# A change to a kernel

A Trainium2 kernel in raw Bass. Each change is traced through the code before it is run; then its result is given, and at the end why.

## The inputs

From the reference program:

~~~python
kernel_name = 'mk_adj_resnorm_d4_adj_r2_5c4e47'
~~~

The reference program's inputs, by name, type and shape:

~~~text
x: float32 [32, 256, 384]
adj: float32 [32, 256, 256]
L0_gnn_Wq: float32 [384, 384]
L0_gnn_bq: float32 [384]
L0_gnn_Wk: float32 [384, 384]
L0_gnn_bk: float32 [384]
L0_gnn_Wv: float32 [384, 384]
L0_gnn_bv: float32 [384]
L0_gnn_beta: float32 []
L1_gnn_Wq: float32 [384, 384]
L1_gnn_Wk: float32 [384, 384]
L1_gnn_Wv: float32 [384, 384]
L1_gnn_bv: float32 [384]
L1_gnn_Wo: float32 [384, 384]
L1_gnn_bo: float32 [384]
L2_gnn_Wl: float32 [2, 384, 384]
L2_gnn_bl: float32 [2, 384]
L2_gnn_Ws: float32 [2, 384, 384]
L2_gnn_bs: float32 [2, 384]
L2_gnn_Wr: float32 [2, 384, 384]
L2_gnn_br: float32 [2, 384]
L2_gnn_ln_w: float32 [2, 384]
L2_gnn_ln_b: float32 [2, 384]
L3_gnn_Wq: float32 [384, 384]
L3_gnn_Wk: float32 [384, 384]
L3_gnn_Wv: float32 [384, 384]
L3_gnn_bv: float32 [384]
L3_gnn_Wo: float32 [384, 384]
L3_gnn_bo: float32 [384]
~~~

## The kernel

This version passes the check below. Parts that the changes do not touch are left out, as marked.

~~~python
from contextlib import ExitStack
import concourse.bass as bass
from concourse import mybir
P = 128
B, N, D, H = 32, 256, 384, 12
HD = D // H
GP = 2
PAIRS = B // GP
QT = N // P
T = GP * QT
TOK = GP * N
KC = D // P
J = P // HD
NH = GP * H
GROUPS = H // J
NPT = 8
NPB = 3
NSH = 3
SUBS = 2
UNITS = GP * SUBS
MASKED = 9.0e15
FMAX = 3.4e38
LN_EPS, L2_LN_EPS, L2_SUM_EPS = 1e-5, 1e-12, 1e-10
RSQRT_MAGIC = float(0x5F3759DF)
NEWTON = 3
ALU = mybir.AluOpType
ACT = mybir.ActivationFunctionType
F32 = mybir.dt.float32
F32R = mybir.dt.float32r
I32 = mybir.dt.int32
AX = mybir.AxisListType
ESTIMATE = 3
BEGUN = 2 * QT + ESTIMATE
LAG_T, LAG_PV = 2, 4
NAT, ONT = 4, 9
OUT, SUM, ESTIMATED, APPLY = 0, 1, 4, 7
KEEP_RES, KEEP_EDGE = 4, 2
FOLDS = 4
FOLDED = N // 4
PROJ_AT = {0: (0, 1), 1: (2,), 2: (3, 4), 3: (5,), 4: (6,), 5: (7,), 6: (8,), 8: (9,), 10: (10,)}
PROJ_USES = 3 * KC + QT
K_USE, Q_USE, V_USE = KC, 2 * KC, 3 * KC
HEADS_USE = {False: (3, 4, 5), True: (5, 8, 11)}
END_USE = {False: (6, 7), True: (12, 13, 15, 16, 18, 19)}
ATT_USES = {False: 5, True: 9}
class Sem:
    def __init__(self, handle, credit):
        self.h, self.credit, self.base, self.per = handle, credit, credit, 0
    def at(self, unit, k):
        i, per_iteration, n = unit
        return i * (per_iteration * self.per) + (self.base + n * self.per + k)
def graph(i, n):
    return (i, GP, n)
def of_parity(i, n):
    return (i, 1, n // GP)
def stage_unit(i, u):
    return (i, UNITS, u)
def wait_apart(eng, s, value):
    eng.wait_ge(s.h, value)
    eng.nop(nofuse=True)
class Norm:
    def __init__(self, sb, name):
        self.stats, self.mv = sb(name + "stats", [P, QT, 6]), sb(name + "mv", [P, QT, 2])
        self.var, self.half = sb(name + "var", [P, QT]), sb(name + "half", [P, QT], I32)
        self.rstd = sb(name + "rstd", [P, QT])
class Layer:
    def __init__(self, n):
        self.n = n
        self.attn = n != 2
        self.proj = n in (1, 3)
        if n == 0:
            self.mats = ["L0_gnn_Wk", "L0_gnn_Wq", "L0_gnn_Wv"]
            self.scale = HD ** -0.5
        elif n == 2:
            self.mats = [f"L2_gnn_{m}{s}" for s in range(SUBS) for m in ("Wl", "Ws", "Wr")]
            self.scale = D ** -0.5
        else:
            self.mats = [f"L{n}_gnn_{m}" for m in ("Wk", "Wq", "Wv", "Wo")]
            self.scale = D ** -0.5
        if self.proj:
            self.steps = 3 + BEGUN
        elif self.attn:
            self.steps = 1 + QT + BEGUN
        else:
            self.first_steps = QT + BEGUN
            self.sum_steps = self.first_steps + 3 * QT
            self.steps = self.sum_steps + BEGUN
        self.n_bias = {0: 4, 1: 2, 2: 10, 3: 2}[n]
    def alloc(self, sb):
        n = f"L{self.n}_"
        self.x, self.res = sb(n + "x", [P, T, D]), sb(n + "res", [P, T, D])
        self.adj = sb(n + "adj", [P, T, N])
        self.y = sb(n + "y", [P, T, D])
        self.stage = sb(n + "stage", [P, 2, KC, D])
        self.w_hi = sb(n + "w_hi", [P, len(self.mats), KC, D], F32R)
        self.w_lo = sb(n + "w_lo", [P, len(self.mats), KC, D], F32R)
        self.xT = sb(n + "xT", [P, 2, KC, N], F32R)
        self.norms = [Norm(sb, f"{n}{name}") for name in (("out_", "sub_") if n == "L2_" else ("out_",))]
        self.tmp = sb(n + "tmp", [P, QT])
        if self.attn:
            self.edge = sb(n + "edge", [P, T, N])
            self.negmax, self.total = sb(n + "negmax", [P, NH, QT]), sb(n + "total", [P, NH, QT])
            self.rz = sb(n + "rz", [P, NH, QT])
            self.probs = sb(n + "probs", [P, NPB, QT, N])
            self.kq_parts = sb(n + "kq_parts", [P, 4, KC, N], F32R)
            self.kq_stack = sb(n + "kq_stack", [3 * HD, GP, J, 2, KC, N], F32R)
            self.v = sb(n + "v", [P, T, D])
            self.v_bias = sb(n + "v_bias", [P, D])
            self.shifted = sb(n + "shifted", [P, NSH, QT, N])
            self.pT = sb(n + "pT", [P, NPT, QT, N])
            self.oT = sb(n + "oT", [P, GROUPS, N])
            self.o = sb(n + "o", [P, QT, D])
            if self.proj:
                self.absmax = sb(n + "absmax", [P, NH, QT])
                self.fold = sb(n + "fold", [P, QT, N // 2])
                self.folded = sb(n + "folded", [P, FOLDS, QT, FOLDED])
                self.onT = sb(n + "onT", [P, QT, 2, KC, P], F32R)
                self.o_bias = sb(n + "o_bias", [P, D])
            else:
                self.neg_beta = sb(n + "neg_beta", [P, 1])
                self.kq_bias = sb(n + "kq_bias", [P, 2, KC])
        else:
            self.h = sb(n + "h", [P, T, D])
            self.hp = sb(n + "hp", [P, 3, T, D])
            self.rows = sb(n + "rows", [P, SUBS, 5, D])
            self.e, self.delta = sb(n + "e", [P, QT, N]), sb(n + "delta", [P, QT, N])
            self.dT = sb(n + "dT", [P, 6, P])
            self.rowmax, self.negmax = sb(n + "rowmax", [P, QT]), sb(n + "negmax", [P, QT])
            self.total, self.dsum = sb(n + "total", [P, QT]), sb(n + "dsum", [P, QT])
            self.diag, self.rdel = sb(n + "diag", [P, T]), sb(n + "rdel", [P, T])
            self.scr = sb(n + "scr", [P, P])
            self.c = sb(n + "c", [P, QT, D])
    def bias_loads(self, w):
        n = f"L{self.n}_gnn_"
        def row(name):
            return w[name].rearrange("(a d) -> a d", a=1).broadcast_to([P, D])
        if self.n == 0:
            yield self.neg_beta[:], w[n + "beta"].rearrange("(a d) -> a d", a=1).broadcast_to([P, 1])
            yield self.v_bias[:], row(n + "bv")
            for kq, name in enumerate(("bk", "bq")):
                yield self.kq_bias[:, kq, :], w[n + name]
        elif self.n == 2:
            for s in range(SUBS):
                for m, name in enumerate(("bl", "bs", "br", "ln_w", "ln_b")):
                    yield self.rows[:, s, m, :], w[n + name][s:s + 1, :].broadcast_to([P, D])
        else:
            yield self.v_bias[:], row(n + "bv")
            yield self.o_bias[:], row(n + "bo")
PRODUCTS = ((0, 0), (0, 1), (0, 2), (1, 0), (1, 2), (1, 1))
EDGES_AT = 4
def halves(eng, half):
    half(-1, 1, False, False, True)
    half(0, 0, False, True, True)
    half(0, 1, True, True, True)
    with eng.Fori(1, PAIRS - 1) as i:
        half(i, 0, True, True, True)
        half(i, 1, True, True, True)
    half(PAIRS - 1, 0, True, True, True)
    half(PAIRS - 1, 1, True, True, False)
    half(PAIRS, 0, True, False, False)
    half(PAIRS, 1, False, False, False)
def units(eng, unit):
    def pair(i, before, last):
        order = [(0, 1), (1, 0), (0, 2), (1, 1)]
        hurried = 1 if isinstance(i, int) and i == 0 else None
        if isinstance(i, int) and i == PAIRS - 1:
            order.remove((0, 2))
            order += [None]
            hurried = 2
        for u, this in enumerate(order, 1):
            unit(i, u, this, before, last, u == hurried, u - 1 == hurried)
            before, last = this, before
    unit(0, 0, (0, 0), None, None, False, False)
    pair(0, (0, 0), None)
    with eng.Fori(1, PAIRS - 1) as i:
        pair(i, (1, -1), (0, 0))
    pair(PAIRS - 1, (1, -1), (0, 0))
    unit(PAIRS, 1, None, None, (1, -1), False, False)
def first_unit(i, n):
    if isinstance(i, int) and GP * i + n == 0:
        return (0, UNITS, 0)
    return (i, UNITS, SUBS * n - 1)
def is_graph(i, n):
    return not isinstance(i, int) or 0 <= GP * i + n < B
def head_at(i, b, s, lag, prev, cur):
    if s >= lag:
        return (b, s - lag) if cur else None
    return (b - 1, s - lag + H) if prev else None
def head_ahead(i, b, s, cur, nxt):
    if s < H - 1:
        return (b, s + 1) if cur else None
    return (b + 1, 0) if nxt else None
def build(nc, x_in, adj_in, w, out):
    ctx = ExitStack()
    with ctx:
        def sb(name, shape, dt=F32):
            return ctx.enter_context(nc.sbuf_tensor(name, shape, dt))
        sems = []
        def sem(name, credit=0):
            sems.append(Sem(ctx.enter_context(nc.semaphore(name)), credit))
            return sems[-1]
        def bank(name):
            return ctx.enter_context(nc.psum_tensor(name, [P, 512], F32))
        proj_ps = [bank(f"proj{r}") for r in range(2)]
        att_ps = [bank(f"att{r}") for r in range(2)]
        sc_ps = [bank(f"scores{r}") for r in range(2)]
        pt_ps = [bank(f"probsT{r}") for r in range(2)]
        ident = sb("ident", [P, P])
        ahead = sb("ahead", [P, P])
        behind = sb("behind", [P, P])
        init_done = sem("init_done")
        x_loaded = [sem(f"x_loaded{b}") for b in range(GP)]
        adj_loaded = [sem(f"adj_loaded{b}") for b in range(GP)]
        stored = [sem(f"stored{b}", 16) for b in range(GP)]
        w_loaded = [sem(f"w_loaded{m}") for m in range(2)]
        b_loaded = sem("b_loaded")
        stacked = [sem(f"stacked{j}") for j in range(J)]
        w_hi, w_lo = sem("w_hi"), sem("w_lo")
        pool_step = sem("pool_step")
        edge_step = sem("edge_step")
        newton_step = sem("newton_step")
        kept = sem("kept")
        edge_ready = sem("edge_ready")
        rstd_ready = sem("rstd_ready")
        proj_full = sem("proj_full")
        proj_hi = sem("proj_hi")
        proj_free = sem("proj_free", 2)
# ... lines 228 to 240 left out
        pt_act, pt_dve = sem("pt_act", 2), sem("pt_dve", 2)
        ln_step = sem("ln_step")
        y_ready = sem("y_ready", 2)
        red_done, max_ready = sem("red_done"), sem("max_ready")
        delta_ready = sem("delta_ready")
        d_step = sem("d_step")
        hp_ready = sem("hp_ready")
        xs = [x_in] + [nc.dram_tensor(f"x_after{n}", (B * N, D), F32, kind="Internal").ap()
                       for n in range(3)] + [out]
        adj_v = adj_in.rearrange("(n b) (q p) k -> b n p q k", b=GP, p=P)
        def nodes(ap):
            return ap.rearrange("(n b q p) d -> b n p q d", b=GP, q=QT, p=P)
        layers = [Layer(n) for n in range(4)]
        for L in layers:
            with ExitStack() as own:
                L.alloc(lambda name, shape, dt=F32: own.enter_context(nc.sbuf_tensor(name, shape, dt)))
        def enter(L):
            for b in range(GP):
                x_loaded[b].per = adj_loaded[b].per = stored[b].per = 16
            kept.per = y_ready.per = 1
            ln_step.per = L.steps
            if L.attn:
                for s in stacked:
                    s.per = 16 * 3
                proj_full.per, proj_hi.per = PROJ_USES, 3 * KC
                proj_free.per = PROJ_USES if L.proj else 3 * KC
                proj_act.per = 0 if L.proj else QT
                oT_ready.per = GROUPS
                att_free.per = (3 if L.proj else 1) * QT
                att_full.per = att_free.per
                heads_full.per = GROUPS
                att_hi.per = QT if L.proj else 0
                sc_full.per = sc_read.per = exp_done.per = ptp_full.per = H
                abs_done.per = H // 2 if L.proj else 0
                fold_half.per = fold_done.per = H if L.proj else 0
                edge_ready.per = rstd_ready.per = 1
                edge_step.per = 2 if L.n == 0 else 0
                newton_step.per = 4 * NEWTON
                pt_act.per, pt_dve.per = (H, 0) if L.proj else (H // 2, H // 2)
            else:
                proj_full.per, proj_hi.per, proj_free.per, proj_act.per = KC + 3 * QT, KC, KC, 3 * QT
                att_full.per = att_free.per = 1 + QT
                sc_full.per = exp_done.per = red_done.per = max_ready.per = delta_ready.per = QT
                d_step.per = 3 * QT
                hp_ready.per = 3 * QT
                newton_step.per = SUBS * 4 * NEWTON
                rstd_ready.per = SUBS
        def leave(L):
            for s in sems:
                s.base += s.per * PAIRS * (GP if L.attn else UNITS)
                s.per = 0
            for s in (*x_loaded, *adj_loaded, *stored):
                s.base -= 16 * PAIRS * ((GP if L.attn else UNITS) - 1)
            if not L.attn:
                for s in (kept, y_ready):
                    s.base -= PAIRS * (UNITS - GP)
            for m in range(2):
                w_loaded[m].base += 16 * len(L.mats[m::2])
            w_hi.base += len(L.mats)
            w_lo.base += len(L.mats)
            b_loaded.base += 16 * L.n_bias
        def heads_bank(L, n, gr):
            return att_ps[(ATT_USES[L.proj] * (n % GP) + HEADS_USE[L.proj][gr]) % 2]
        def end_bank(L, n, k):
            return att_ps[(ATT_USES[L.proj] * (n % GP) + END_USE[L.proj][k]) % 2]
        def begin():
            for s in sems:
                s.base, s.per = s.credit, 0
        block = ctx.enter_context(nc.Block())
        @block.sync
        def _(sp):
            begin()
            for b in range(GP):
                sp.sem_inc(stored[b].h, 16)
            for L in layers:
                enter(L)
                if L.n:
                    for b in range(GP):
                        sp.wait_ge(stored[b].h, stored[b].base)
                src_x, dst_x = nodes(xs[L.n]), nodes(xs[L.n + 1])
                def load_x(i, n):
                    b = n % GP
                    sp.dma_start(L.x[:, QT * b:QT * b + QT, :], src_x[b][i + n // GP]).then_inc(x_loaded[b].h, 16)
                def load_adj(i, n):
                    b = n % GP
                    sp.dma_start(L.adj[:, QT * b:QT * b + QT, :], adj_v[b][i + n // GP]
                                 ).then_inc(adj_loaded[b].h, 16)
                def load(i, n):
                    load_x(i, n)
                    load_adj(i, n)
                def store(i, n):
                    b = n % GP
                    wait_apart(sp, y_ready, y_ready.at(graph(i, n), 1))
                    sp.dma_start(dst_x[b][i + n // GP], L.y[:, QT * b:QT * b + QT, :]).then_inc(stored[b].h, 16)
                load(0, 0)
                for m, name in enumerate(L.mats):
                    if m >= 2:
                        sp.wait_ge(w_lo.h, w_lo.base + m - 1)
                    sp.dma_start(L.stage[:, m % 2, :, :],
                                 w[name].rearrange("(c p) n -> p c n", p=P)).then_inc(w_loaded[m % 2].h, 16)
                    if m == 0:
                        for dst, src in L.bias_loads(w):
                            sp.dma_start(dst, src).then_inc(b_loaded.h, 16)
                load(0, 1)
                def half(i, b, prev, cur, nxt):
                    if is_graph(i, b) and is_graph(i, b + GP):
                        wait_apart(sp, kept, kept.at(graph(i, b), 1))
                        wait_apart(sp, edge_ready, edge_ready.at(graph(i, b), 1))
                        wait_apart(sp, proj_full, proj_full.at(graph(i, b), KC))
                        load(i, b + GP)
                    if nxt:
                        g, nb = graph(i, b + 1), (b + 1) % GP
                        wait_apart(sp, proj_free, proj_free.at(g, V_USE))
                        for j in range(J):
                            for r, (first, step) in enumerate(((0, 2), (0, 3), (1, 1))):
                                sp.dma_start(L.kq_stack[HD * r:HD * r + HD, nb, j, :, :, :].bitcast(F32),
                                             L.kq_parts[HD * j:HD * j + HD, first:first + step + 1:step, :, :]
                                             .bitcast(F32)).then_inc(stacked[j].h, 16)
                    if is_graph(i, b - 2):
                        store(i, b - 2)
                def pair(i):
                    if is_graph(i, -1):
                        store(i, -1)
                    for n, second in ((3, False), (2, True), (4, False), (3, True)):
                        if second and n == 3:
                            store(i, 0)
                        if not is_graph(i, n):
                            continue
                        if second:
                            wait_apart(sp, delta_ready, delta_ready.at(stage_unit(i, 2 * (n - 1)), QT))
                            load_adj(i, n)
                        else:
                            wait_apart(sp, proj_full, proj_full.at(first_unit(i, n - GP), KC))
                            wait_apart(sp, kept, kept.at(graph(i, n - GP), 1))
                            load_x(i, n)
                if L.attn:
                    halves(sp, half)
                else:
                    sp.wait_ge(proj_full.h, proj_full.at(first_unit(0, 0), KC))
                    sp.wait_ge(kept.h, kept.at(graph(0, 0), 1))
                    load_x(0, GP)
                    pair(0)
                    with sp.Fori(1, PAIRS - 2) as i:
                        pair(i)
                    pair(PAIRS - 2)
                    pair(PAIRS - 1)
                    store(PAIRS, -1)
                leave(L)
            for b in range(GP):
                sp.wait_ge(stored[b].h, stored[b].base)
        @block.gpsimd
        def _(pool):
            begin()
            g_ = nc.gpsimd
            pool.sem_inc(fold_done.h, NSH)
            g_.memset(ident[:], 0.0).then_inc(pool_step.h, 1)
            g_.memset(ahead[:], 1.0).then_inc(pool_step.h, 1)
            g_.memset(behind[:], 1.0).then_inc(pool_step.h, 1)
            pool.wait_ge(pool_step.h, 3)
            g_.affine_select(out=ident[:], in_=ident[:], compare_op=ALU.not_equal, fill=1.0, base=0,
                             pattern=[[-1, P]], channel_multiplier=1).then_inc(init_done.h, 1)
            g_.affine_select(out=ahead[:], in_=ahead[:], compare_op=ALU.is_gt, fill=0.0, base=0,
                             pattern=[[1, P]], channel_multiplier=-1).then_inc(init_done.h, 1)
            g_.affine_select(out=behind[:], in_=behind[:], compare_op=ALU.is_gt, fill=0.0, base=0,
                             pattern=[[-1, P]], channel_multiplier=1).then_inc(init_done.h, 1)
            def keep_residual(L, i, n, prev=False):
                g, b = graph(i, n), n % GP
                pool.wait_ge(x_loaded[b].h, x_loaded[b].at(of_parity(i, n), 16))
                if not L.attn:
                    if prev:
                        wait_apart(pool, ln_step, ln_step.at((i, UNITS, SUBS * n - 2), L.sum_steps))
                    pool.nop(nofuse=True)
                    tiles = slice(QT * b, QT * b + QT)
                    g_.tensor_copy(L.res[:, tiles, :], L.x[:, tiles, :]).then_inc(kept.h, 1)
                    return
                if prev:
# ... lines 417 to 421 left out
                for t in range(QT * b, QT * b + QT):
                    ins = g_.tensor_tensor(L.res[:, t, :], L.x[:, t, :], row[:], ALU.add)
                ins.then_inc(kept.h, 1)
            def keep_edge(L, i, n, prev):
                g, b = graph(i, n), n % GP
                tiles = slice(QT * b, QT * b + QT)
                if prev:
                    pool.wait_ge(sc_read.h, sc_read.at(g, -H))
                wait_apart(pool, adj_loaded[b], adj_loaded[b].at(of_parity(i, n), 16))
                if L.n == 0:
                    g_.tensor_scalar(L.edge[:, tiles, :], L.adj[:, tiles, :], 0.0, MASKED, ALU.is_le, ALU.mult
                                     ).then_inc(edge_step.h, 1)
                    g_.tensor_scalar(L.adj[:, tiles, :], L.adj[:, tiles, :], L.neg_beta[:], None, ALU.mult
# ... lines 435 to 438 left out
                else:
                    g_.tensor_scalar(L.edge[:, tiles, :], L.adj[:, tiles, :], -1.0 if L.n == 1 else -2.0,
                                     None, ALU.mult).then_inc(edge_ready.h, 1)
            def newton(L, norm, g, estimated, first=0):
                pool.wait_ge(ln_step.h, ln_step.at(g, estimated))
                for step in range(first, first + 4 * NEWTON, 4):
                    g_.tensor_tensor(L.tmp[:], norm.rstd[:], norm.rstd[:], ALU.mult).then_inc(newton_step.h, 1)
                    pool.wait_ge(newton_step.h, newton_step.at(g, step + 1))
                    g_.tensor_tensor(L.tmp[:], L.tmp[:], norm.var[:], ALU.mult).then_inc(newton_step.h, 1)
                    wait_apart(pool, newton_step, newton_step.at(g, step + 2))
                    g_.tensor_scalar(L.tmp[:], L.tmp[:], -0.5, 1.5, ALU.mult, ALU.add).then_inc(newton_step.h, 1)
                    pool.wait_ge(newton_step.h, newton_step.at(g, step + 3))
                    g_.tensor_tensor(norm.rstd[:], norm.rstd[:], L.tmp[:], ALU.mult).then_inc(newton_step.h, 1)
                    pool.wait_ge(newton_step.h, newton_step.at(g, step + 4))
                pool.sem_inc(rstd_ready.h, 1)
            def half(L, i, b, prev, cur, nxt):
                for s in range(H):
                    at = head_ahead(i, b, s, cur, nxt)
                    if at and L.proj:
                        g, h = graph(i, at[0]), at[1]
                        pool.wait_ge(fold_done.h, fold_done.at(g, h))
                        pool.wait_ge(sc_read.h, sc_read.at(g, h + 1))
                        g_.tensor_tensor(L.fold[:], L.shifted[:, h % NSH, :, 0:N // 2],
                                         L.shifted[:, h % NSH, :, N // 2:N], ALU.add).then_inc(fold_half.h, 1)
                        pool.wait_ge(abs_done.h, abs_done.at(g, h // 2 + 1 - FOLDS // 2))
                        pool.wait_ge(fold_half.h, fold_half.at(g, h + 1))
                        g_.tensor_tensor(L.folded[:, h % FOLDS, :, :], L.fold[:, :, 0:FOLDED],
                                         L.fold[:, :, FOLDED:2 * FOLDED], ALU.add).then_inc(fold_done.h, 1)
                    if nxt and s == KEEP_EDGE:
                        keep_edge(L, i, b + 1, prev)
                    if cur and s == KEEP_RES:
                        keep_residual(L, i, b, is_graph(i, b - 2))
                    if is_graph(i, b - 2) and s == ESTIMATED:
                        newton(L, L.norms[0], graph(i, b - 2), L.steps)
            for L in layers:
                enter(L)
                pool.wait_ge(b_loaded.h, b_loaded.base + 16 * L.n_bias)
                if L.n == 0:
                    g_.tensor_scalar(L.neg_beta[:], L.neg_beta[:], -1.0, None, ALU.mult).then_inc(pool_step.h, 1)
                    pool.wait_ge(pool_step.h, 4)
                if L.attn:
                    halves(pool, lambda *a: half(L, *a))
                else:
                    def unit(i, u, this, before, last, early, done):
                        def biases(ns):
                            for n in ns:
                                q, m = PRODUCTS[n]
                                pool.wait_ge(proj_act.h, proj_act.at(stage_unit(i, u), n + 1))
                                hp = L.hp[:, m, QT * (u % 2) + q, :]
                                g_.tensor_tensor(hp, hp, L.rows[:, this[0], m, :], ALU.add
                                                 ).then_inc(hp_ready.h, 1)
                        gp = stage_unit(i, u - 1)
                        if last and last[0] == 1:
                            newton(L, L.norms[0], stage_unit(i, u - 2), L.steps, 4 * NEWTON)
                        if before:
                            newton(L, L.norms[1], gp, L.first_steps)
                            if before[0] == 0:
                                pool.sem_inc(rstd_ready.h, 1)
                                pool.sem_inc(newton_step.h, 4 * NEWTON)
                        if this:
                            biases(range(len(PRODUCTS)))
                            if this[0] == 0:
                                keep_residual(L, i, this[1], is_graph(i, this[1] - GP))
# ... lines 502 to 504 left out
        def _(pe):
            begin()
            pe.sem_inc(ptp_full.h, NPB)
            pe.wait_ge(init_done.h, 3)
            t_ = nc.tensor
            def parts3(ps, lhsT, rhs):
                terms = [(c, a, b) for c in range(KC) for a, b in ((0, 0), (0, 1), (1, 0))]
                for n, (c, a, b) in enumerate(terms):
                    mm = t_.matmul(ps, lhsT(a, c), rhs(b, c), start=n == 0, stop=n == len(terms) - 1)
                return mm
            for L in layers:
                enter(L)
                def w_part(m):
                    return lambda a, c: (L.w_hi, L.w_lo)[a][:, m, c, :]
                def transpose_chunk(ps, src, b, c):
                    for q in range(QT):
                        mm = t_.transpose(ps[:, P * q:P * q + P], src[:, QT * b + q, P * c:P * c + P], ident[:])
                    return mm
                def project(i, n, u):
                    g, b = graph(i, n), n % GP
                    ps = proj_ps[(PROJ_USES * b + u) % 2]
                    free = proj_free if L.proj or u >= 2 else proj_act
                    pe.wait_ge(free.h, free.at(g, u - 1))
                    if u == 0:
                        pe.wait_ge(x_loaded[b].h, x_loaded[b].at(of_parity(i, n), 16))
                    if u < K_USE:
                        mm = transpose_chunk(ps, L.x, b, u)
                    elif u < V_USE:
                        if u == K_USE:
                            pe.wait_ge(proj_free.h, proj_free.at(g, KC))
                        m, c = divmod(u - K_USE, KC)
                        mm = parts3(ps[:, 0:N], lambda a, k: w_part(m)(a, k)[:, P * c:P * c + P],
                                    lambda a, k: L.xT[:, a, k, :])
                    else:
                        q = u - V_USE
                        mm = parts3(ps[:, 0:D], lambda a, k: L.xT[:, a, k, P * q:P * q + P], w_part(2))
                    mm.then_inc(proj_full.h, 1)
                def scores(g, b, h):
                    j, c = divmod(h, KC)
                    if c == 0:
                        pe.wait_ge(stacked[j].h, stacked[j].at(g, 16 * 3))
                    pe.wait_ge(sc_read.h, sc_read.at(g, h + 1 - 2))
                    for q in range(QT):
                        mm = t_.matmul(sc_ps[h % 2][:, N * q:N * q + N],
                                       L.kq_stack[:, b, j, 1, c, P * q:P * q + P],
                                       L.kq_stack[:, b, j, 0, c, :], start=True, stop=True)
                    mm.then_inc(sc_full.h, 1)
                def half(i, b, prev, cur, nxt):
                    for s in range(H):
# ... lines 554 to 626 left out
                        if nxt:
                            for u in PROJ_AT.get(s, ()):
                                project(i, b + 1, u)
                def unit(i, u, this, before, last, early, done):
                    g, gp = stage_unit(i, u), stage_unit(i, u - 1)
                    p_bank = proj_full.per * u
                    if this:
                        s, n = this
                        b = n % GP
                        if s == 0:
                            pe.wait_ge(x_loaded[b].h, x_loaded[b].at(of_parity(i, n), 16))
                        else:
                            pe.wait_ge(ln_step.h, ln_step.at(first_unit(i, n), L.steps))
# ... lines 640 to 645 left out
                        for q in range(QT):
                            pe.wait_ge(exp_done.h, exp_done.at(g, q + 1 - 2))
                            parts3(sc_ps[q][:, 0:N], lambda a, k: L.xT[:, a, k, P * q:P * q + P],
                                   lambda a, k: L.xT[:, a, k, :]).then_inc(sc_full.h, 1)
                    if before:
                        pe.wait_ge(att_free.h, att_free.at(gp, 1))
                        pe.wait_ge(hp_ready.h, hp_ready.at(gp, 3 * QT - 1))
                        for it in range(QT):
                            ps = att_ps[(3 * (u - 1) + 1 + it) % 2]
                            for n_, (blk, m, jt) in enumerate([((0, 0, 0), (1, 0, 1), (3, 2, 0)),
                                                               ((2, 0, 1), (4, 2, 0), (5, 2, 1))][it]):
                                mm = t_.matmul(ps[:, 0:D], L.dT[:, blk, :], L.hp[:, m, QT * ((u - 1) % 2) + jt, :],
                                               start=n_ == 0, stop=n_ == 2)
                            mm.then_inc(att_full.h, 1)
                    if this:
                        for k, (q, m) in enumerate(PRODUCTS):
                            if k == EDGES_AT:
                                pe.wait_ge(delta_ready.h, delta_ready.at(g, QT))
                                pe.wait_ge(att_free.h, att_free.at(g, -1))
                                for jt in range(QT):
                                    for it in range(QT):
                                        mm = t_.transpose(att_ps[3 * u % 2][:, N * jt + P * it:N * jt + P * it + P],
                                                          L.delta[:, it, P * jt:P * jt + P], ident[:])
                                mm.then_inc(att_full.h, 1)
                            free, f = (proj_free, KC - 1 + k) if k < 2 else (proj_act, k - 1)
                            pe.wait_ge(free.h, free.at(g, f))
                            parts3(proj_ps[(p_bank + KC + k) % 2][:, 0:D],
                                   lambda a, k: L.xT[:, a, k, P * q:P * q + P], w_part(3 * s + m)
                                   ).then_inc(proj_full.h, 1)
                pe.wait_ge(w_lo.h, w_lo.base + len(L.mats))
                if L.attn:
                    halves(pe, half)
                else:
                    units(pe, unit)
                leave(L)
        @block.scalar
        def _(act):
            begin()
            act.sem_inc(exp_done.h, NSH)
            act.sem_inc(pt_act.h, 2)
            act.sem_inc(proj_act.h, 2)
            a_ = nc.scalar
            for L in layers:
                enter(L)
                for m in range(len(L.mats)):
                    act.wait_ge(w_loaded[m % 2].h, w_loaded[m % 2].base + 16 * (m // 2 + 1))
                    kq = L.attn and m < 2
                    f = -L.scale if L.attn and m == 1 else 1.0
                    for c in range(KC):
                        src, dst = L.stage[:, m % 2, c, :], L.w_hi[:, m, c, :]
                        if kq:
                            for k in range(KC):
                                ins = a_.activation(dst[:, P * k:P * k + P].rearrange("p (j d) -> p j d", j=J),
                                                    src.rearrange("p (j c d) -> p c j d", j=J, c=KC)[:, k],
                                                    ACT.Copy, scale=f)
                        else:
                            ins = a_.activation(dst, src, ACT.Copy, scale=f)
                    ins.then_inc(w_hi.h, 1)
                if L.n == 0:
                    act.wait_ge(b_loaded.h, b_loaded.base + 16 * L.n_bias)
                    act.wait_ge(w_lo.h, w_lo.base + len(L.mats))
                def project(i, n, u):
                    g, b = graph(i, n), n % GP
                    ps = proj_ps[(PROJ_USES * b + u) % 2]
                    if u >= V_USE and L.proj:
                        return
                    act.wait_ge(proj_full.h, proj_full.at(g, u + 1))
                    if u >= V_USE:
                        a_.activation(L.v[:, QT * b + u - V_USE, :], ps[:, 0:D], ACT.Copy).then_inc(proj_act.h, 1)
                    elif u < K_USE:
                        a_.activation(L.xT[:, 0, u, :], ps[:, 0:N], ACT.Copy).then_inc(proj_hi.h, 1)
                    else:
                        m, c = divmod(u - K_USE, KC)
                        if u == K_USE:
                            for j in range(J):
                                act.wait_ge(stacked[j].h, stacked[j].at(g, 0))
                        if L.n == 0:
                            a_.activation(L.kq_parts[:, 2 * m, c, :], ps[:, 0:N], ACT.Identity,
# ... lines 724 to 726 left out
                def half(i, b, prev, cur, nxt):
                    for s in range(H):
                        if nxt:
                            for u in PROJ_AT.get(s - 1, ()):
                                project(i, b + 1, u)
                        if cur:
                            g = graph(i, b)
                            act.wait_ge(sc_read.h, sc_read.at(g, s + 1))
                            act.wait_ge(ptp_full.h, ptp_full.at(g, s + 1 - NPB))
                            for q in range(QT):
                                ins = a_.activation(L.probs[:, s % NPB, q, :], L.shifted[:, s % NSH, q, :],
                                                    ACT.Exp, scale=-1.0, bias=L.negmax[:, H * b + s, q:q + 1],
                                                    accum_out=L.total[:, H * b + s, q:q + 1])
                            ins.then_inc(exp_done.h, 1)
                        if prev and L.proj and s == ONT + 1:
                            for q in range(QT):
                                u = QT + q
                                act.wait_ge(att_full.h, att_full.at(graph(i, b - 1), u + 1))
                                a_.activation(L.onT[:, q, 0, :, :].rearrange("p c n -> p (c n)"),
                                              end_bank(L, b - 1, u)[:, 0:D], ACT.Copy
                                              ).then_inc(att_hi.h, 1)
                        at = head_at(i, b, s, LAG_T, prev, cur)
                        if at and (L.proj or at[1] % 2 == 0):
                            n, h = at
                            act.wait_ge(ptp_full.h, ptp_full.at(graph(i, n), h + 1))
                            a_.activation(L.pT[:, (H * (n % GP) + h) % NPT, :, :].rearrange("p k n -> p (k n)"),
                                          pt_ps[h % 2][:], ACT.Copy).then_inc(pt_act.h, 1)
                        at = head_at(i, b, s, LAG_PV, prev, cur)
                        if at and at[1] % J == J - 1:
                            n, gr = at[0], at[1] // J
                            act.wait_ge(heads_full.h, heads_full.at(graph(i, n), gr + 1))
                            a_.activation(L.oT[:, gr, :], heads_bank(L, n, gr)[:, 0:N],
                                          ACT.Copy).then_inc(oT_ready.h, 1)
                def unit(i, u, this, before, last, early, done):
                    if not this:
                        return
                    g = stage_unit(i, u)
                    p_bank = proj_full.per * u
                    for c in range(KC):
                        act.wait_ge(proj_full.h, proj_full.at(g, c + 1))
                        a_.activation(L.xT[:, 0, c, :], proj_ps[(p_bank + c) % 2][:, 0:N], ACT.Copy
                                      ).then_inc(proj_hi.h, 1)
                    for q in range(QT):
                        act.wait_ge(max_ready.h, max_ready.at(g, q + 1))
                        a_.activation(L.e[:, q, :], sc_ps[q][:, 0:N], ACT.Exp, scale=L.scale,
                                      bias=L.negmax[:, q:q + 1], accum_out=L.total[:, q:q + 1]
                                      ).then_inc(exp_done.h, 1)
                    if not (isinstance(i, int) and i == 0 and u < 2):
                        act.wait_ge(att_free.h, att_free.at(stage_unit(i, u - 2), 1 + QT))
                    for k, (q, m) in enumerate(PRODUCTS):
                        act.wait_ge(proj_full.h, proj_full.at(g, KC + k + 1))
                        a_.activation(L.hp[:, m, QT * (u % 2) + q, :], proj_ps[(p_bank + KC + k) % 2][:, 0:D],
                                      ACT.Copy).then_inc(proj_act.h, 1)
                if L.attn:
                    halves(act, half)
                else:
                    units(act, unit)
                leave(L)
        @block.vector
        def _(dve):
# ... lines 787 to 790 left out
            dve.sem_inc(pt_dve.h, 2)
            dve.sem_inc(y_ready.h, 2)
            dve.sem_inc(abs_done.h, 1)
            v_ = nc.vector
            dve.wait_ge(init_done.h, 3)
            for L in layers:
                enter(L)
                for m in range(len(L.mats)):
                    dve.wait_ge(w_hi.h, w_hi.base + m + 1)
                    kq = L.attn and m < 2
                    f = -L.scale if L.attn and m == 1 else 1.0
                    if L.n == 0 and m == 1:
                        dve.wait_ge(b_loaded.h, b_loaded.base + 16 * L.n_bias)
                        v_.tensor_scalar(L.kq_bias[:, 1, :], L.kq_bias[:, 1, :], f, None, ALU.mult)
                    for c in range(KC):
                        src, hi, dst = L.stage[:, m % 2, c, :], L.w_hi[:, m, c, :], L.w_lo[:, m, c, :]
                        if kq:
                            for k in range(KC):
                                sl = slice(P * k, P * k + P)
                                ins = v_.scalar_tensor_tensor(
                                    out=dst[:, sl].rearrange("p (j d) -> p j d", j=J),
                                    in0=src.rearrange("p (j c d) -> p c j d", j=J, c=KC)[:, k], scalar=f,
                                    in1=hi[:, sl].bitcast(F32).rearrange("p (j d) -> p j d", j=J),
                                    op0=ALU.mult, op1=ALU.subtract)
                        else:
                            ins = v_.scalar_tensor_tensor(out=dst, in0=src, scalar=f, in1=hi.bitcast(F32),
                                                          op0=ALU.mult, op1=ALU.subtract)
                    ins.then_inc(w_lo.h, 1)
                dve.wait_ge(b_loaded.h, b_loaded.base + 16 * L.n_bias)
                dve.wait_ge(w_lo.h, w_lo.base + len(L.mats))
                class Chain:
                    def __init__(self, unit, n=0, norm=0):
                        self.unit, self.n, self.norm = unit, n, L.norms[norm]
                    def step(self, ins, wait=True, more=0):
                        self.n += 1 + more
                        ins.then_inc(ln_step.h, 1 + more)
                        if wait:
                            self.wait()
                    def wait(self):
                        wait_apart(dve, ln_step, ln_step.at(self.unit, self.n))
                    def estimate(self, eps):
                        self.wait()
                        self.step(v_.tensor_scalar(self.norm.var[:], self.norm.mv[:, :, 1], eps, None, ALU.add))
                        self.step(v_.tensor_scalar(self.norm.half[:], self.norm.var[:].bitcast(I32), 1, None,
                                                   ALU.logical_shift_right))
                        self.step(v_.tensor_scalar(self.norm.rstd[:].bitcast(I32), self.norm.half[:], -1.0, RSQRT_MAGIC,
                                                   ALU.mult, ALU.add), wait=False)
                    def statistics(self, tiles, eps):
                        for q, tile in enumerate(tiles):
                            self.step(v_.bn_stats(self.norm.stats[:, q, :], tile), wait=q == QT - 1)
                        for q in range(QT):
                            self.step(v_.bn_aggr(self.norm.mv[:, q, :], self.norm.stats[:, q, :]), wait=q == QT - 1)
                        self.estimate(eps)
                    def statistics_of(self, q, tile):
                        self.wait()
                        self.step(v_.bn_stats(self.norm.stats[:, q, :], tile))
                        self.step(v_.bn_aggr(self.norm.mv[:, q, :], self.norm.stats[:, q, :]), wait=False)
                def apply(b):
                    for q in range(QT):
                        tile = L.y[:, QT * b + q, :]
                        ins = v_.tensor_scalar(tile, tile, L.norms[0].mv[:, q, 0:1], L.norms[0].rstd[:, q:q + 1],
                                               ALU.subtract, ALU.mult)
                    ins.then_inc(y_ready.h, 1)
                def y_free(i, n):
                    dve.wait_ge(stored[n % GP].h, stored[n % GP].at(of_parity(i, n), 0))
                def low(dst, ps, hi, bias=None):
                    hi = hi.bitcast(F32)
                    if bias is None:
                        return v_.tensor_tensor(dst, ps, hi, ALU.subtract)
                    return v_.scalar_tensor_tensor(out=dst, in0=ps, scalar=bias, in1=hi,
                                                   op0=ALU.add, op1=ALU.subtract)
# ... lines 862 to 878 left out
                def half(i, b, prev, cur, nxt):
# ... lines 880 to 885 left out
                    for s in range(H):
# ... lines 887 to 918 left out
                        if is_graph(i, b - 2) and SUM <= s < SUM + QT:
# ... lines 920 to 924 left out
                            if L.proj:
                                dve.wait_ge(att_full.h, att_full.at(gpp, 2 * QT + q + 1))
                                v_.tensor_tensor(L.y[:, t, :], end_bank(L, b - 2, 2 * QT + q)[:, 0:D],
                                                 L.res[:, t, :], ALU.add).then_inc(att_free.h, 1)
                            else:
                                dve.wait_ge(att_free.h, att_free.at(gpp, q + 1))
# ... lines 931 to 972 left out
                def normalise(i, chain, what):
# ... lines 974 to 995 left out
                    assert chain.n == (L.sum_steps if sp_ else L.steps)
                def unit(i, u, this, before, last, early, done):
                    g, gp = stage_unit(i, u), stage_unit(i, u - 1)
                    if this:
# ... lines 1000 to 1036 left out
                    if this:
                        s, n = this
                        if s == 0:
                            dve.wait_ge(adj_loaded[n % GP].h, adj_loaded[n % GP].at(of_parity(i, n), 16))
                        for q in range(QT):
                            t = QT * (u % 2) + q
# ... lines 1043 to 1058 left out
                        def block_of(jt, it):
                            return att_ps[3 * u % 2][:, N * jt + P * it:N * jt + P * it + P]
# ... lines 1061 to 1076 left out
def kernel(**inputs):
# ... lines 1078 to 1082 left out
    def give(name, a):
        a = np.ascontiguousarray(a)
        arrays[name] = a
        aps[name] = nc.dram_tensor(name, a.shape, mybir.dt.from_np(a.dtype), kind="ExternalInput").ap()
# ... lines 1087 to 1103 left out
    out = nc.dram_tensor("out", (B * N, D), F32, kind="ExternalOutput").ap()
# ... lines 1105 to 1108 left out
~~~

## The check

Each version is built for the chip and then run in the instruction-level simulator with its race detector on. The run must end, and the outputs must be finite and agree with the reference within bounds. A version can fail by a data race, a semaphore race, a deadlock, NaN or inf, wrong values, a read of memory that it has not written, or a refusal by the build. The simulator fills memory that was never written with NaN and refuses most reads of bytes that still belong to an earlier tile.

## Change 1, to the kernel above

~~~diff
--- before.py
+++ after.py
@@ -16,6 +16,7 @@
 NPT = 8
 NPB = 3
 NSH = 3
+STAGES = 4
 SUBS = 2
 UNITS = GP * SUBS
 MASKED = 9.0e15
@@ -91,7 +92,6 @@
         self.x, self.res = sb(n + "x", [P, T, D]), sb(n + "res", [P, T, D])
         self.adj = sb(n + "adj", [P, T, N])
         self.y = sb(n + "y", [P, T, D])
-        self.stage = sb(n + "stage", [P, 2, KC, D])
         self.w_hi = sb(n + "w_hi", [P, len(self.mats), KC, D], F32R)
         self.w_lo = sb(n + "w_lo", [P, len(self.mats), KC, D], F32R)
         self.xT = sb(n + "xT", [P, 2, KC, N], F32R)
@@ -212,7 +212,7 @@
         x_loaded = [sem(f"x_loaded{b}") for b in range(GP)]
         adj_loaded = [sem(f"adj_loaded{b}") for b in range(GP)]
         stored = [sem(f"stored{b}", 16) for b in range(GP)]
-        w_loaded = [sem(f"w_loaded{m}") for m in range(2)]
+        w_loaded = [sem(f"w_loaded{m}") for m in range(STAGES)]
         b_loaded = sem("b_loaded")
         stacked = [sem(f"stacked{j}") for j in range(J)]
         w_hi, w_lo = sem("w_hi"), sem("w_lo")
@@ -250,7 +250,11 @@
         adj_v = adj_in.rearrange("(n b) (q p) k -> b n p q k", b=GP, p=P)
         def nodes(ap):
             return ap.rearrange("(n b q p) d -> b n p q d", b=GP, q=QT, p=P)
+        stage = sb("stage", [P, STAGES, KC, D])
         layers = [Layer(n) for n in range(4)]
+        all_mats = [name for L in layers for name in L.mats]
+        for n, L in enumerate(layers):
+            L.first = sum(len(before.mats) for before in layers[:n])
         for L in layers:
             with ExitStack() as own:
                 L.alloc(lambda name, shape, dt=F32: own.enter_context(nc.sbuf_tensor(name, shape, dt)))
@@ -294,8 +298,6 @@
             if not L.attn:
                 for s in (kept, y_ready):
                     s.base -= PAIRS * (UNITS - GP)
-            for m in range(2):
-                w_loaded[m].base += 16 * len(L.mats[m::2])
             w_hi.base += len(L.mats)
             w_lo.base += len(L.mats)
             b_loaded.base += 16 * L.n_bias
@@ -314,9 +316,6 @@
                 sp.sem_inc(stored[b].h, 16)
             for L in layers:
                 enter(L)
-                if L.n:
-                    for b in range(GP):
-                        sp.wait_ge(stored[b].h, stored[b].base)
                 src_x, dst_x = nodes(xs[L.n]), nodes(xs[L.n + 1])
                 def load_x(i, n):
                     b = n % GP
@@ -332,16 +331,32 @@
                     b = n % GP
                     wait_apart(sp, y_ready, y_ready.at(graph(i, n), 1))
                     sp.dma_start(dst_x[b][i + n // GP], L.y[:, QT * b:QT * b + QT, :]).then_inc(stored[b].h, 16)
-                load(0, 0)
-                for m, name in enumerate(L.mats):
-                    if m >= 2:
-                        sp.wait_ge(w_lo.h, w_lo.base + m - 1)
-                    sp.dma_start(L.stage[:, m % 2, :, :],
-                                 w[name].rearrange("(c p) n -> p c n", p=P)).then_inc(w_loaded[m % 2].h, 16)
-                    if m == 0:
-                        for dst, src in L.bias_loads(w):
-                            sp.dma_start(dst, src).then_inc(b_loaded.h, 16)
+                def load_matrix(k):
+                    if k >= STAGES:
+                        sp.wait_ge(w_lo.h, k - STAGES + 1)
+                    sp.dma_start(stage[:, k % STAGES, :, :],
+                                 w[all_mats[k]].rearrange("(c p) n -> p c n", p=P)
+                                 ).then_inc(w_loaded[k % STAGES].h, 16)
+                def load_next(b):
+                    sp.wait_ge(stored[b].h, stored[b].at(of_parity(PAIRS, b), 0))
+                    sp.dma_start(L.x[:, 0:QT, :], dst_x[b][0]).then_inc(x_loaded[b].h, 16)
+                    sp.dma_start(L.adj[:, 0:QT, :], adj_v[b][0]).then_inc(adj_loaded[b].h, 16)
+                if L.n == 0:
+                    load(0, 0)
+                    for k in range(len(L.mats)):
+                        load_matrix(k)
+                else:
+                    sp.wait_ge(y_ready.h, y_ready.base)
+                for dst, src in L.bias_loads(w):
+                    sp.dma_start(dst, src).then_inc(b_loaded.h, 16)
+                for k in range(L.first + STAGES, L.first + len(L.mats)):
+                    load_matrix(k)
+                if L.n:
+                    sp.wait_ge(stored[1].h, stored[1].base)
                 load(0, 1)
+                end = L.first + len(L.mats)
+                for k in range(end, min(end + STAGES, len(all_mats))):
+                    load_matrix(k)
                 def half(i, b, prev, cur, nxt):
                     if is_graph(i, b) and is_graph(i, b + GP):
                         wait_apart(sp, kept, kept.at(graph(i, b), 1))
@@ -358,6 +373,8 @@
                                              .bitcast(F32)).then_inc(stacked[j].h, 16)
                     if is_graph(i, b - 2):
                         store(i, b - 2)
+                        if L.n < 3 and isinstance(i, int) and (i, b) == (PAIRS, 0):
+                            load_next(0)
                 def pair(i):
                     if is_graph(i, -1):
                         store(i, -1)
@@ -384,6 +401,7 @@
                         pair(i)
                     pair(PAIRS - 2)
                     pair(PAIRS - 1)
+                    load_next(0)
                     store(PAIRS, -1)
                 leave(L)
             for b in range(GP):
@@ -514,6 +532,8 @@
                 return mm
             for L in layers:
                 enter(L)
+                if L.n:
+                    pe.wait_ge(y_ready.h, y_ready.base)
                 def w_part(m):
                     return lambda a, c: (L.w_hi, L.w_lo)[a][:, m, c, :]
                 def transpose_chunk(ps, src, b, c):
@@ -527,6 +547,8 @@
                     pe.wait_ge(free.h, free.at(g, u - 1))
                     if u == 0:
                         pe.wait_ge(x_loaded[b].h, x_loaded[b].at(of_parity(i, n), 16))
+                    if isinstance(i, int) and i < 0 and u in (K_USE, Q_USE, V_USE):
+                        pe.wait_ge(w_lo.h, w_lo.base + (len(L.mats) if u == V_USE else u // KC))
                     if u < K_USE:
                         mm = transpose_chunk(ps, L.x, b, u)
                     elif u < V_USE:
@@ -672,7 +694,8 @@
                             parts3(proj_ps[(p_bank + KC + k) % 2][:, 0:D],
                                    lambda a, k: L.xT[:, a, k, P * q:P * q + P], w_part(3 * s + m)
                                    ).then_inc(proj_full.h, 1)
-                pe.wait_ge(w_lo.h, w_lo.base + len(L.mats))
+                if not L.attn:
+                    pe.wait_ge(w_lo.h, w_lo.base + len(L.mats))
                 if L.attn:
                     halves(pe, half)
                 else:
@@ -688,11 +711,14 @@
             for L in layers:
                 enter(L)
                 for m in range(len(L.mats)):
-                    act.wait_ge(w_loaded[m % 2].h, w_loaded[m % 2].base + 16 * (m // 2 + 1))
+                    number = L.first + m
+                    act.wait_ge(w_loaded[number % STAGES].h, 16 * (number // STAGES + 1))
+                    if L.n and m == 0:
+                        act.wait_ge(y_ready.h, y_ready.base)
                     kq = L.attn and m < 2
                     f = -L.scale if L.attn and m == 1 else 1.0
                     for c in range(KC):
-                        src, dst = L.stage[:, m % 2, c, :], L.w_hi[:, m, c, :]
+                        src, dst = stage[:, number % STAGES, c, :], L.w_hi[:, m, c, :]
                         if kq:
                             for k in range(KC):
                                 ins = a_.activation(dst[:, P * k:P * k + P].rearrange("p (j d) -> p j d", j=J),
@@ -803,7 +829,7 @@
                         dve.wait_ge(b_loaded.h, b_loaded.base + 16 * L.n_bias)
                         v_.tensor_scalar(L.kq_bias[:, 1, :], L.kq_bias[:, 1, :], f, None, ALU.mult)
                     for c in range(KC):
-                        src, hi, dst = L.stage[:, m % 2, c, :], L.w_hi[:, m, c, :], L.w_lo[:, m, c, :]
+                        src, hi, dst = stage[:, (L.first + m) % STAGES, c, :], L.w_hi[:, m, c, :], L.w_lo[:, m, c, :]
                         if kq:
                             for k in range(KC):
                                 sl = slice(P * k, P * k + P)
~~~

### Trace

1. Hunks in order.
- `STAGES = 4`.
- `Layer.alloc` loses `stage`, so `w_hi` now follows `y`.
- Four `w_loaded` semaphores replace two.
- A shared `stage` of [128, 4, 3, 384], `all_mats` and `L.first` are added.
- `leave` no longer moves `w_loaded.base`.
- SP loses its start-of-layer wait on both `stored`, and gains `load_matrix`, `load_next`, a `y_ready` wait and a `stored[1]` wait.
- `load_next(0)` is called at `half(PAIRS, 0)` for layers 0 and 1, and after `pair(PAIRS - 1)` in layer 2.
- PE gets a `y_ready` wait and `w_lo` waits inside `project`; the full `w_lo` wait stays only for layer 2.
- ACT and DVE index `stage` by global matrix number, and ACT waits on `y_ready`.

2. Space. The shared stage is 4·3·384·4 = 18432 bytes against 9216 before. For a proj layer:
- x, res, adj and y: 22528. Weights: 36864. xT: 6144. Running total 65536.
- edge 4096, three small tables 576, probs 6144, kq_parts 12288, kq_stack 49152: 137792.
- v 6144, v_bias 1536, shifted 6144, pT 16384, oT 3072, o 3072: 174144.
- absmax 192, fold 1024, folded 2048, onT 6144, o_bias 1536: 185088. The norm adds about 100.
- Three masks 1536 and stage 18432 give about 205160.

The Trainium skill's SBUF page leaves about 208 KiB = 212992 bytes, so roughly 7.8 KB remain. Layer 2 is far smaller: its weights are 55296, hp 18432 and rows 15360. Everything fits.

3. Matrix numbering. The layers hold 3, 4, 6 and 4 matrices, so `L.first` is 0, 3, 7, 13 and there are 17 in all. Loads issued:
- Layer 0: 0, 1, 2, then 3..6.
- Layer 1: `range(7, 7)` is empty, then 7..10.
- Layer 2: `range(11, 13)` gives 11 and 12, then 13..16.
- Layer 3: `range(17, 17)` is empty, and so is the last range.

Each number is loaded exactly once. ACT waits `16 * (number // STAGES + 1)` on semaphore `number % STAGES`. Number 12 is the fourth load on semaphore 0, value 64, and 12//4+1 = 4 agrees.

4. Can load k overwrite a stage slot still being read? `sp.wait_ge(w_lo.h, k - STAGES + 1)` for k = 4 asks for 1, meaning matrix 0 has been split. For k = 16 it asks for 13, meaning matrices 0..12. The `w_lo` credit and `per` are 0, so absolute counts are right. DVE increments on the last chunk after waiting for `w_hi`, which also covers ACT's reads. Loads k and k+4 on one semaphore are therefore never in flight together, which answers the DMA page's warning about a shared semaphore.

5. Can those SP waits block for ever? In layer 0, k = 6 needs `w_lo` 3. DVE needs `b_loaded` before matrix 1, and the biases are issued before the prefetch loop. In layer 2, k = 11 needs 8: matrix 7 was prefetched, and ACT waits only for the previous layer's `y_ready`. k = 16 needs 13, the last layer-2 matrix, already loaded. In layers 1 and 2 SP has issued the biases by then too, and DVE's per-matrix loop needs nothing else. No cycle appears.

6. `load_next` in attention layers. At `half(PAIRS, 0)`, `store(16, -2)` stores graph 30, the last even one. The wait is `stored[0].at((16,1,0),0)` = base + 256, which is all sixteen even stores complete. So the DRAM read of `dst_x[0][0]` is ordered after its write, as are SP's later even loads of the next layer. The destination is x and adj slot 0. The destination slots are free by then: SP has waited for `y_ready` of graph 30, which follows the residual add and the scores of graph 30, and so the reads of those slots. DVE's softmax lines are left out, but y depends on their result.

7. Who reads the loaded bytes under the next layer's name? `self.x, self.res`, then `adj`, then `y` come first in every `alloc`, with equal shapes, after the persistent `stage`; each layer's stack is released before the next. The addresses coincide, so writing the old `L.x` fills the new one. Count: `x_loaded[0]` receives 15 loads in the layer plus the one from `load_next`. `leave` adds 512−256 = 256 in attention and 1024−768 = 256 in layer 2. Equal.

8. Layer 2. In `pair(15)`, `store(15, 0)` runs before the `continue` for n = 3, so graph 30 is issued. `load_next(0)` then waits for it, and `store(PAIRS, -1)` follows. Graph 30's second stage used adj slot 0 before its `y_ready`. DVE does not need SP's last store in order to finish graph 31, so the blocked SP holds nobody.

9. The removed `stored` wait protected the next layer's memory. What replaces it, engine by engine?
- SP: `y_ready.base` after `leave` is 2 + 32 per layer, exactly the last apply. Biases go out after it.
- ACT: waits for the same value before its first `w_hi` write.
- PE: waits at entry, before touching `proj_ps` or reading x.
- Pool: waits for `b_loaded` of the new layer, whose DMAs were issued after SP's wait.
- DVE: made the increment itself, and its first new writes follow `w_hi`.

The last apply of graph 31 consumes PE, ACT and Pool results for that graph, so old reads of weights, kq_stack and hp precede it.

10. The store of graph 31 may still be reading y slot 1. Do new writes overlap it? y has the same address in all layers, and biases, weights and edge lie beyond it. New writes to y go through `y_free`, which waits for `stored[n % GP]` at base for n = 1: all odd stores. The caller is in left-out code, but `y_free` is unchanged. `load(0, 1)` reads DRAM odd graph 1 after `stored[1].base`. That closes the DRAM side.

11. PE starting before the weights are ready. `half(-1, 1, ...)` calls `project(-1, 2, u)`: graph 0, since -1·2+2 = 0. For u = 3 it waits for base+1 and reads matrix 0; u = 6 waits for base+2 and reads matrix 1; u = 9 waits for all and reads matrix 2. Uses come in rising order, so u = 4, 5, 7, 8, 10 are covered. Wo is covered by `len(L.mats)` at u = 9. u = 0..2 only transpose x, after `x_loaded`, with bank reuse held by `proj_free` or `proj_act`. ACT serves them once its splits finish, and those splits do not depend on PE's new-layer work. Layer 2 keeps its full wait.

12. Semaphore meaning. `b_loaded` of layer L+1 is incremented only after every layer-L waiter passed. `x_loaded[0]`'s extra 16 comes after graph 30 finished, so no layer-L wait can be met by it. `stored[1]` for the new layer rises only after its own y is ready. Nothing ambiguous is left.

13. Weighing. No printed line gives a fault. The riskiest access is `load_next` writing slot 0 through the old layer's x and reading DRAM freshly stored; `sp.wait_ge(stored[b].h, stored[b].at(of_parity(PAIRS, b), 0))` closes both sides. The second is the next layer's weight writes into old memory, closed by `act.wait_ge(y_ready.h, y_ready.base)`. The remaining risk lies in left-out accesses that might outlive the last `y_ready`. The forecast is a pass.

Verdict before the run: it passes the check (chance of passing: 88 in 100).

### Result

The version read memory that it had not written, or went out of bounds.

~~~text
RuntimeError: Attempt to read data for sbuf tensor L1_adj (id: 40) accessed memory that's potentially conflicting with
  - L0_adj (line 260, 
~~~

## Trying a fix

The message, cut after `line 260,`, refuses a read of `L1_adj` because its bytes conflict with `L0_adj`. `load_next` runs in layer 0 at `half(PAIRS, 0)` and writes slot 0 through `L.adj`, the handle `L0_adj`. Layer 1 issues no further load of graph 0, since `load(0, 0)` now runs only for layer 0. Its `keep_edge` therefore reads `L1_adj` slot 0 from bytes that still belong to `L0_adj`. Equal addresses do not transfer that ownership. Change 1's two destination lines in `load_next` set this off, and the `L.x` line has the same slip. A repair can name the next layer's tensors in both writes, also for layer 2 into layer 3; reading old handles instead would touch many places.

~~~diff
--- before.py
+++ after.py
@@ -340,6 +340,7 @@
                 def load_next(b):
                     sp.wait_ge(stored[b].h, stored[b].at(of_parity(PAIRS, b), 0))
-                    sp.dma_start(L.x[:, 0:QT, :], dst_x[b][0]).then_inc(x_loaded[b].h, 16)
-                    sp.dma_start(L.adj[:, 0:QT, :], adj_v[b][0]).then_inc(adj_loaded[b].h, 16)
+                    after = layers[L.n + 1]
+                    sp.dma_start(after.x[:, 0:QT, :], dst_x[b][0]).then_inc(x_loaded[b].h, 16)
+                    sp.dma_start(after.adj[:, 0:QT, :], adj_v[b][0]).then_inc(adj_loaded[b].h, 16)
                 if L.n == 0:
                     load(0, 0)
~~~

Both prefetches now write through the handles that the next layer reads, so slot 0 belongs to `L1_adj` and `L1_x` by the time of their first reads. Addresses, counts and space stay the same, and layer 3 never calls `load_next`. The main risk is a left-out late read of slot 0 through the old handle, or an ordering fault that the refusal hid at a layer boundary. Slot 1 bytes stay untouched for graph 31, so a pass is likelier. Chance of passing: 80 in 100.

The patched version passed the check.

The pass confirms that naming the next layer's tensors in `load_next` satisfies the check. Addresses, waits and counts are unchanged, so by the printed allocation the program does what it did before, and the patch only quiets the check (the patched version was not run on a chip). It gives up nothing of the change. The message reports only the bytes that the `adj` line writes, so it does not show that both destination lines set off the refusal. No run tested the `x` line apart from the `adj` line, so the need for it is not proven alone.

## Why change 1 failed

The rule that decides the case is the check's stated one: it "refuses most reads of bytes that still belong to an earlier tile". Before the change, `load(0, 0)` ran inside each layer and wrote slot 0 under the reader's own name. On a chip change 1 as first written would likely read the right data (not run): the four tensors lie at equal addresses, and `adj_loaded` orders the load before the read.

The trace in hindsight. Step 7 went wrong. It asked the deciding question, "Who reads the loaded bytes under the next layer's name?", and closed it with "The addresses coincide, so writing the old `L.x` fills the new one." That holds for the addresses, but the check tracks which tensor owns the bytes, and its text states the refusal. The line `self.adj = sb(n + "adj", [P, T, N])`, which gives each layer its own tensor, was enough to raise the doubt.

Step 13 repeats the error with "No printed line gives a fault". It names `load_next`'s write through the old layer's x the riskiest access, then closes it with the `stored` wait, which orders events and says nothing of the tensor's name.

The byte sums of step 2 and the matrix numbering of step 3 hold on a recount. The `x_loaded` count of step 7, 15 loads plus the one from `load_next`, holds for layers 1 and 2 only: layer 0 also issues `load(0, 0)`, and layer 3 has no `load_next`. The values that the waits expect still agree.

To carry over. When a prefetch moves a load across a boundary where buffers are allocated anew, check that the write and the first read use the same tensor object; equal addresses do not satisfy a checker that tracks ownership.
